# One shared ring of seven PSUM banks for attention score, probability and misc tiles

A Trainium2 kernel in raw Bass, reviewed for correctness before it was run.

## The reference

~~~python
import numpy as np
import jax
import jax.numpy as jnp
def _softmax(x, axis=-1):
    return jax.nn.softmax(x, axis=axis)
def _gelu(x):
    return jax.nn.gelu(x, approximate=True)
def _silu(x):
    return jax.nn.silu(x)
def _sigmoid(x):
    return jax.nn.sigmoid(x)
def _layernorm(x, axis=-1, eps=1e-05):
    m = jnp.mean(x, axis=axis, keepdims=True)
    v = jnp.var(x, axis=axis, keepdims=True)
    return (x - m) / jnp.sqrt(v + eps)
def _scatter_add(tgt, idx, src, axis=0):
    return tgt.at[idx].add(src)
def _segment_sum(src, seg, n):
    return jax.ops.segment_sum(src, seg, n)
kernel_name = 'mk_seq_preln_d1_jaxref_r4_bfd567'
def setup_inputs(seed: int=0):
    np.random.seed(seed)
    _w = jnp.asarray
    def _L0_attn_setup():
        import jax, jax.numpy as jnp
        import numpy as np
        EMBED = 512
        D_COMPR = 128
        D_ROPE = 128
        N_HEADS = 8
        HEAD_DIM = D_COMPR // N_HEADS
        B, S = (4, 512)
        def _lin(x, w, b):
            return jnp.einsum('bsi,oi->bso', x, w) + b
        def _rope_emb(seq_len):
            inv_freq = 1.0 / 10000.0 ** (jnp.arange(0, D_ROPE, 2, dtype=jnp.float32) / D_ROPE)
            t = jnp.arange(seq_len, dtype=jnp.float32)
            freqs = jnp.einsum('i,j->ij', t, inv_freq)
            return jnp.concatenate([freqs, freqs], axis=-1)
        def _apply_rope(x, emb):
            cos, sin = (jnp.cos(emb), jnp.sin(emb))
            x1, x2 = jnp.split(x, 2, axis=-1)
            rot = jnp.concatenate([-x2, x1], axis=-1)
            return x * cos + rot * sin
        key = jax.random.key(seed)
        ks = jax.random.split(key, 20)
        sc = 0.02
        inp = {'x': jax.random.normal(ks[0], (B, S, EMBED), dtype=jnp.float32)}
        def w(k, o, i):
            return jax.random.normal(k, (o, i), dtype=jnp.float32) * sc
        inp['CQ_w'] = w(ks[1], D_COMPR, EMBED)
        inp['CQ_b'] = jnp.zeros((D_COMPR,), jnp.float32)
        inp['CQC_w'] = w(ks[2], D_COMPR - D_ROPE, D_COMPR)
        inp['CQC_b'] = jnp.zeros((D_COMPR - D_ROPE,), jnp.float32)
        inp['CQR_w'] = w(ks[3], D_ROPE, EMBED)
        inp['CQR_b'] = jnp.zeros((D_ROPE,), jnp.float32)
        inp['CKV_w'] = w(ks[4], D_COMPR, EMBED)
        inp['CKV_b'] = jnp.zeros((D_COMPR,), jnp.float32)
        inp['CKR_w'] = w(ks[5], D_ROPE, EMBED)
        inp['CKR_b'] = jnp.zeros((D_ROPE,), jnp.float32)
        inp['CKC_w'] = w(ks[6], D_COMPR - D_ROPE, D_COMPR)
        inp['CKC_b'] = jnp.zeros((D_COMPR - D_ROPE,), jnp.float32)
        inp['CV_w'] = w(ks[7], D_COMPR, D_COMPR)
        inp['CV_b'] = jnp.zeros((D_COMPR,), jnp.float32)
        inp['OUT_w'] = w(ks[8], EMBED, D_COMPR)
        inp['OUT_b'] = jnp.zeros((EMBED,), jnp.float32)
        return inp
    _L0_attn_in = _L0_attn_setup()
    def _L0_ffn_setup():
        import jax, jax.numpy as jnp
        import numpy as np
        B, S, D = (2, 512, 512)
        E, H, TOP_K = (8, 352, 2)
        SH = 352
        ROUTED_SCALE = 2.5
        key = jax.random.key(seed)
        ks = jax.random.split(key, 8)
        std = 0.02
        return {'x': jax.random.normal(ks[0], (B, S, D), jnp.float32), 'gate_w': jax.random.normal(ks[1], (E, D), jnp.float32) * std, 'w1': jax.random.normal(ks[2], (E, D, H), jnp.float32) * std, 'w3': jax.random.normal(ks[3], (E, D, H), jnp.float32) * std, 'w2': jax.random.normal(ks[4], (E, H, D), jnp.float32) * std, 'sw1': jax.random.normal(ks[5], (D, SH), jnp.float32) * std, 'sw3': jax.random.normal(ks[6], (D, SH), jnp.float32) * std, 'sw2': jax.random.normal(ks[7], (SH, D), jnp.float32) * std}
    _L0_ffn_in = _L0_ffn_setup()
    _d = {'L0_attn_x': _L0_attn_in['x'], 'L0_attn_CQ_w': _L0_attn_in['CQ_w'], 'L0_attn_CQ_b': _L0_attn_in['CQ_b'], 'L0_attn_CQC_w': _L0_attn_in['CQC_w'], 'L0_attn_CQC_b': _L0_attn_in['CQC_b'], 'L0_attn_CQR_w': _L0_attn_in['CQR_w'], 'L0_attn_CQR_b': _L0_attn_in['CQR_b'], 'L0_attn_CKV_w': _L0_attn_in['CKV_w'], 'L0_attn_CKV_b': _L0_attn_in['CKV_b'], 'L0_attn_CKR_w': _L0_attn_in['CKR_w'], 'L0_attn_CKR_b': _L0_attn_in['CKR_b'], 'L0_attn_CKC_w': _L0_attn_in['CKC_w'], 'L0_attn_CKC_b': _L0_attn_in['CKC_b'], 'L0_attn_CV_w': _L0_attn_in['CV_w'], 'L0_attn_CV_b': _L0_attn_in['CV_b'], 'L0_attn_OUT_w': _L0_attn_in['OUT_w'], 'L0_attn_OUT_b': _L0_attn_in['OUT_b'], 'L0_ffn_gate_w': _L0_ffn_in['gate_w'], 'L0_ffn_w1': _L0_ffn_in['w1'], 'L0_ffn_w2': _L0_ffn_in['w2'], 'L0_ffn_w3': _L0_ffn_in['w3'], 'L0_ffn_sw1': _L0_ffn_in['sw1'], 'L0_ffn_sw2': _L0_ffn_in['sw2'], 'L0_ffn_sw3': _L0_ffn_in['sw3']}
    _x0 = _d['L0_attn_x']
    _d['L0_attn_x'] = jax.random.normal(jax.random.fold_in(jax.random.key(seed), 1), (2, 2048, 512), dtype=_x0.dtype)
    del _x0
    return _d
def reference(L0_attn_x, L0_attn_CQ_w, L0_attn_CQ_b, L0_attn_CQC_w, L0_attn_CQC_b, L0_attn_CQR_w, L0_attn_CQR_b, L0_attn_CKV_w, L0_attn_CKV_b, L0_attn_CKR_w, L0_attn_CKR_b, L0_attn_CKC_w, L0_attn_CKC_b, L0_attn_CV_w, L0_attn_CV_b, L0_attn_OUT_w, L0_attn_OUT_b, L0_ffn_gate_w, L0_ffn_w1, L0_ffn_w2, L0_ffn_w3, L0_ffn_sw1, L0_ffn_sw2, L0_ffn_sw3):
    def _L0_attn_ref(x, CQ_w, CQ_b, CQC_w, CQC_b, CQR_w, CQR_b, CKV_w, CKV_b, CKR_w, CKR_b, CKC_w, CKC_b, CV_w, CV_b, OUT_w, OUT_b):
        import jax, jax.numpy as jnp
        import numpy as np
        EMBED = 512
        D_COMPR = 128
        D_ROPE = 128
        N_HEADS = 8
        HEAD_DIM = D_COMPR // N_HEADS
        B, S = (4, 512)
        def _lin(x, w, b):
            return jnp.einsum('bsi,oi->bso', x, w) + b
        def _rope_emb(seq_len):
            inv_freq = 1.0 / 10000.0 ** (jnp.arange(0, D_ROPE, 2, dtype=jnp.float32) / D_ROPE)
            t = jnp.arange(seq_len, dtype=jnp.float32)
            freqs = jnp.einsum('i,j->ij', t, inv_freq)
            return jnp.concatenate([freqs, freqs], axis=-1)
        def _apply_rope(x, emb):
            cos, sin = (jnp.cos(emb), jnp.sin(emb))
            x1, x2 = jnp.split(x, 2, axis=-1)
            rot = jnp.concatenate([-x2, x1], axis=-1)
            return x * cos + rot * sin
        b, s, _ = x.shape
        gelu = lambda t: jax.nn.gelu(t, approximate=False)
        cq = gelu(_lin(x, CQ_w, CQ_b))
        cqc = _lin(cq, CQC_w, CQC_b)
        cqr = _lin(x, CQR_w, CQR_b)
        ckv = gelu(_lin(x, CKV_w, CKV_b))
        ckr = _lin(x, CKR_w, CKR_b)
        ckc = _lin(ckv, CKC_w, CKC_b)
        emb = _rope_emb(s)
        cqr = _apply_rope(cqr, emb)
        ckr = _apply_rope(ckr, emb)
        Q = gelu(jnp.concatenate([cqc, cqr], axis=-1))
        K = gelu(jnp.concatenate([ckc, ckr], axis=-1))
        V = _lin(ckv, CV_w, CV_b)
        Q = Q.reshape(b, s, N_HEADS, HEAD_DIM).transpose(0, 2, 1, 3)
        K = K.reshape(b, s, N_HEADS, HEAD_DIM).transpose(0, 2, 1, 3)
        V = V.reshape(b, s, N_HEADS, HEAD_DIM).transpose(0, 2, 1, 3)
        scale = 1.0 / np.sqrt(HEAD_DIM).astype(np.float32)
        scores = jnp.einsum('bhqd,bhkd->bhqk', Q, K) * scale
        causal = jnp.triu(jnp.ones((s, s), dtype=bool), k=1)
        scores = jnp.where(causal[None, None], -jnp.inf, scores)
        attn = jax.nn.softmax(scores, axis=-1)
        out = jnp.einsum('bhqk,bhkd->bhqd', attn, V)
        out = out.transpose(0, 2, 1, 3).reshape(b, s, D_COMPR)
        return _lin(out, OUT_w, OUT_b)
    def _L0_ffn_ref(x, gate_w, w1, w2, w3, sw1, sw2, sw3):
        import jax, jax.numpy as jnp
        import numpy as np
        B, S, D = (2, 512, 512)
        E, H, TOP_K = (8, 352, 2)
        SH = 352
        ROUTED_SCALE = 2.5
        b, s, d = x.shape
        xt = x.reshape(b * s, d)
        scores = jax.nn.sigmoid(xt @ gate_w.T)
        top_scores, top_idx = jax.lax.top_k(scores, TOP_K)
        top_scores = top_scores / (jnp.sum(top_scores, axis=-1, keepdims=True) + 1e-20)
        top_scores = top_scores * ROUTED_SCALE
        combine = jnp.sum(jax.nn.one_hot(top_idx, E, dtype=xt.dtype) * top_scores[..., None], axis=1)
        h = jnp.einsum('td,edh->eth', xt, w1)
        u = jnp.einsum('td,edh->eth', xt, w3)
        y = jnp.einsum('eth,ehd->etd', jax.nn.silu(h) * u, w2)
        routed = jnp.einsum('etd,te->td', y, combine)
        shared = jax.nn.silu(xt @ sw1) * (xt @ sw3) @ sw2
        return (routed + shared).reshape(b, s, d)
    x = L0_attn_x
    x = x + _L0_attn_ref(_layernorm(x, axis=-1), L0_attn_CQ_w, L0_attn_CQ_b, L0_attn_CQC_w, L0_attn_CQC_b, L0_attn_CQR_w, L0_attn_CQR_b, L0_attn_CKV_w, L0_attn_CKV_b, L0_attn_CKR_w, L0_attn_CKR_b, L0_attn_CKC_w, L0_attn_CKC_b, L0_attn_CV_w, L0_attn_CV_b, L0_attn_OUT_w, L0_attn_OUT_b)
    x = x + _L0_ffn_ref(_layernorm(x, axis=-1), L0_ffn_gate_w, L0_ffn_w1, L0_ffn_w2, L0_ffn_w3, L0_ffn_sw1, L0_ffn_sw2, L0_ffn_sw3)
    return x
_drawn_inputs = setup_inputs
def setup_inputs(seed=0):
    import zlib
    import numpy as np
    out = dict(_drawn_inputs(seed))
    spreads = {'L0_attn_CQ_b': (0.0, 0.1),
     'L0_attn_CQR_b': (0.0, 0.8),
     'L0_attn_CKV_b': (0.0, 0.8),
     'L0_attn_CKR_b': (0.0, 0.8),
     'L0_attn_CV_b': (0.0, 0.332),
     'L0_attn_OUT_b': (0.0, 0.1)}
    factors = {'L0_attn_CQR_w': 8.0, 'L0_attn_CKV_w': 8.0, 'L0_attn_CKR_w': 8.0, 'L0_attn_CV_w': 7.888}
    for name, (base, spread) in spreads.items():
        noise = np.random.default_rng([zlib.crc32(name.encode()), seed]).standard_normal(out[name].shape)
        drawn = base * np.exp(spread * noise) if base else spread * noise
        out[name] = jnp.asarray(drawn.astype(out[name].dtype))
    for name, factor in factors.items():
        out[name] = (out[name] * factor).astype(out[name].dtype)
    return out
~~~

## The kernel before

This version passed the check below.

Parts that the change does not touch are left out, as marked.

~~~python
import numpy as np
import concourse.bass as bass
from concourse import mybir
from contextlib import ExitStack
B, S, D = 2, 2048, 512
T = B * S
C = 128
NH, HD = 8, 16
E, H = 8, 352
TOP_K, ROUTED_SCALE = 2, 2.5
P = 128
DC = D // P
NT = T // P
TB = S // P
CH = 512
NCH = T // CH
CT = CH // P
QC = S // CH
HC = -(-H // P)
HP = HC * P
HL = H - (HC - 1) * P
G = 4
NG = NH // G
VW = 32
NB = TOP_K * T // P + E - 1
NU = B * NG
NA, NBK = 3, 3
TERMS = [(0, 0), (0, 1), (1, 0), (1, 1), (0, 2), (2, 0)]
KR = len(TERMS) * HD
KM = KR + 3
N_RC = 4
EPS = 1e-5
NEG = -1e30
fp32, bf16, fp16, i32 = mybir.dt.float32, mybir.dt.bfloat16, mybir.dt.float16, mybir.dt.int32
ALU = mybir.AluOpType
ACT = mybir.ActivationFunctionType
AX = mybir.AxisListType
CONST = {}
_at = 0
for _n, _w in (("ident", P), ("iota_p", P), ("iota_b", NB), ("rev8", NT * E), ("iota_be", NB * E),
               ("token", TOP_K * NT), ("spare_row", 1), ("den", P)):
    CONST[_n] = (_at, _at + _w)
    _at += _w
CONST_W = _at
CB = {n: (i * P, (i + 1) * P) for i, n in enumerate(("ident", "mask", "mask_t", "before", "ones"))}
def constants():
    c = np.zeros((P, CONST_W), np.float32)
    put = lambda n, v: c.__setitem__((slice(None), slice(*CONST[n])), v)
    put("ident", np.eye(P))
    put("iota_p", np.arange(P)[None])
    put("iota_b", np.arange(NB)[None])
    put("rev8", np.tile(E - np.arange(E), NT)[None])
    put("iota_be", np.repeat(np.arange(NB), E)[None])
    put("token", np.tile(np.arange(NT) * P, TOP_K)[None] + np.arange(P)[:, None] - T)
    put("spare_row", T + np.arange(P)[:, None])
    den = np.zeros((P, P), np.float32)
    for j in range(G):
        den[j * VW + HD, j * VW:(j + 1) * VW] = 1
    put("den", den)
    cb = np.zeros((P, 5 * P), np.float32)
    cb[:, 0:P] = np.eye(P)
    cb[:, P:2 * P] = np.where(np.arange(P)[None] > np.arange(P)[:, None], NEG, 0)
    cb[:, 2 * P:3 * P] = np.where(np.arange(P)[:, None] > np.arange(P)[None], NEG, 0)
    cb[:, 3 * P:4 * P] = np.arange(P)[:, None] < np.arange(P)[None]
    cb[:, 4 * P:5 * P] = 1
    inv = 1.0 / 10000.0 ** (np.arange(0, C, 2, dtype=np.float32) / np.float32(C))
    f = np.arange(S, dtype=np.float32)[None] * inv.astype(np.float32)[:, None]
    f = np.concatenate([f, f]).astype(np.float64)
    sin = np.sin(f)
# ... lines 70 to 80 left out
def attention_plan():
    chunks = [(u, c if u % 2 == 0 else QC - 1 - c) for u in range(NU) for c in range(QC)]
    a_items, b_items, size = [], [], []
    for n, (un, c) in enumerate(chunks):
# ... lines 85 to 91 left out
        for kt in range(last + 1):
# ... lines 93 to 99 left out
            if kt == 0 and n:
                b_items.append((0, ("OC", n - 1, *chunks[n - 1])))
    n = len(chunks) - 1
    b_items += [(0, ("PV", n, *chunks[n], (chunks[n][1] + 1) * CT - 1)), (0, ("OC", n, *chunks[n]))]
    to_rows, to_b, to_out = 2600, 5 * 1024, 1500
    lag = max(size) + to_b + to_rows
    plan, due = [], []
    done = {"a": 0, "b": 0}
    def emit(w, item, side):
        plan.append(item)
        done[side] += w
        while due and due[0][0] <= done["a"] + done["b"]:
            plan.append(due.pop(0)[1])
    def later(distance, item):
        due.append((done["a"] + done["b"] + distance, item))
        due.sort(key=lambda x: x[0])
    at = 0
    for w, item in b_items:
        while at < len(a_items) and done["a"] < done["b"] + lag:
            emit(*a_items[at], "a")
            n = a_items[at][1][1]
            at += 1
            if at == len(a_items) or a_items[at][1][1] != n:
                plan.append(("NP", n, *chunks[n]))
                later(to_rows, ("TR", n, *chunks[n]))
        emit(w, item, "b")
        if item[0] == "OC":
            later(to_out, ("OT", *item[1:]))
    plan += [x[1] for x in due]
    spread, left = [], []
    for x, item in enumerate(plan):
        if item[0] in ("TR", "OT"):
            spread += left
            left = []
        spread.append(item)
        if item[0] == "OT":
            left = [("RC", item[1], q) for q in range(N_RC)]
        elif left and item[0] == "A":
            spread.append(left.pop(0))
        if not any(y[0] == "A" for y in plan[x:]):
            spread += left
            left = []
    return chunks, spread + left
def program(nc, io):
    ctx = ExitStack()
    with ctx:
        sb = lambda name, shape, dt=fp32: ctx.enter_context(nc.sbuf_tensor(name, shape, dt))
        sem = lambda name: ctx.enter_context(nc.semaphore(name))
        dram = lambda name, shape, dt=fp32: nc.dram_tensor(name, shape, dt, kind="Internal").ap()
        qk_parts = dram("qk_parts", [2, 3, C, T], bf16)
        v_rows = dram("v_rows", [T, NH * VW])
        attn_cols = dram("attn_cols", [C, T])
        xn2_rows = dram("xn2_rows", [T + P, D])
        const = sb("const", [P, CONST_W])
        constb = sb("constb", [P, 5 * P], bf16)
        cf = lambda n: const[:, CONST[n][0]:CONST[n][1]]
        cbf = lambda n: constb[:, CB[n][0]:CB[n][1]]
        ident, identb = cf("ident"), cbf("ident")
        out_wt = sb("out_wt", [P, D])
        out_b = sb("out_b", [P, D])
# ... lines 160 to 168 left out
        def carve(words, dt=fp32):
            a = arena[:, cursor[0]:cursor[0] + words]
            cursor[0] += words
            assert cursor[0] <= sh_at
            return a if dt is fp32 else a.bitcast(dt)
        rope = carve(2 * S).rearrange("p (a n) -> p a n", a=2)
        x_in = [carve(CT * D).rearrange("p (t n) -> p t n", t=CT) for _ in range(2)]
        xn_t = [carve(DC * CH).rearrange("p (c n) -> p c n", c=DC) for _ in range(2)]
        gel = [carve(CH) for _ in range(3)]
        rot = [carve(CH) for _ in range(2)]
        rest, rest_k = carve(CH), carve(CH)
        parts = [carve(2 * 3 * CH // 2, bf16).rearrange("p (a b n) -> p a b n", a=2, b=3) for _ in range(2)]
        v_out = [carve(CT * NH * VW).rearrange("p (t h w) -> p t h w", t=CT, h=NH) for _ in range(2)]
        w_in = carve(3 * D).rearrange("p (a n) -> p a n", a=3)
# ... lines 183 to 199 left out
        PS = 2 * G
        probs = carve(PS * CH).rearrange("p (s n) -> p s n", s=PS)
        o_sb = [carve(CH) for _ in range(2)]
        n_sb = [carve(CH) for _ in range(2)]
        inv_den = carve(CH)
        assert cursor[0] <= beside
        b_proj = sb("b_proj", [P, 3])
# ... lines 207 to 210 left out
        N_NORM = 14
# ... lines 212 to 218 left out
        XR = 8
# ... lines 220 to 227 left out
        sel_b = sb("sel_b", [P, NT * E], bf16)
        GR = 4
        x1f, oh_at = x1[:, :, :].rearrange("p a n -> p (a n)"), 6 * NT * E
        oh_row = x1f[:, oh_at:oh_at + 2 * GR * P].rearrange("p (k r n) -> p k r n", k=2, r=GR)
        oh_at += 2 * GR * P
        oh_blk = x1f[:, oh_at:oh_at + 2 * GR * 2 * NB].rearrange("p (k r a n) -> p k r a n", k=2, r=GR, a=2)
        token_rel = sb("token_rel", [P, TOP_K * NT])
        w_slot = sb("w_slot", [P, NB])
        per_e = sb("per_e", [P, 5 * E])
        per_ei = sb("per_ei", [P, E], i32)
        per_s = sb("per_s", [P, 6 * NT])
        slot_f = sb("slot_f", [P, 3, TOP_K * NT])
        slot_t = sb("slot_t", [P, TOP_K * NT], i32)
        eid_f = sb("eid_f", [1, NB])
        psum = ctx.enter_context(nc.psum_tensor("psum", [P, 8, 512], fp32))
        m_bank = psum[0:3 * G, 7, 0:CH // 2].bitcast(bf16)
        s_c = sem("constants_loaded")
        s_cb = sem("bfloat16_constants_ready")
        s_pw = sem("projection_weights_loaded")
        N_PW = 11
        s_rld = sem("rope_loaded")
        s_wt, s_wte = sem("weights_transposed"), sem("weights_t_ready")
        s_x = [sem(f"x_loaded_{i}") for i in range(2)]
        s_ln = sem("ln_chain")
        s_xn = sem("xn_ready")
        s_xt, s_xte = sem("xn_transposed"), sem("xn_t_ready")
        s_pc, s_pq, s_pk = sem("kv_projected"), sem("q_projected"), sem("k_projected")
        s_gc = sem("kv_gelu_ready")
        s_vp = sem("v_projected")
        s_half = sem("rope_halves_ready")
        s_rope = sem("rope_ready")
        s_gel = sem("qk_gelu_ready")
        s_split = sem("split_chain")
        s_parts, s_parts_k, s_split_k = sem("q_parts_ready"), sem("k_parts_ready"), sem("k_split_chain")
        s_vout = sem("v_ready")
        s_vpad = sem("v_pad_set")
        s_pst = [sem(f"parts_stored_{i}") for i in range(2)]
        s_kone = sem("k_ones_set")
        s_stack = [sem(f"stacks_loaded_{g}") for g in range(NG)]
        N_STACK = 2 * len(TERMS)
        s_vld = [sem(f"values_loaded_{g}") for g in range(NG)]
        s_a, s_ar = sem("a_scores_ready"), sem("a_scores_used")
        s_npc, s_np = sem("max_chain"), sem("max_parts_ready")
        s_b, s_e = sem("b_scores_ready"), sem("probs_ready")
        s_pv = sem("pv_groups_done")
        s_oe = sem("chunk_output_copied")
        s_m, s_me = sem("misc_bank_ready"), sem("misc_bank_used")
        s_mld = [sem(f"max_rows_loaded_{i}") for i in range(2)]
        s_att = sem("attention_chunks_ready")
# ... lines 277 to 280 left out
        def pipe(tag):
            names = ("xg_ready", "xt", "xte", "up", "silu", "a", "at", "ate", "dn", "ye", "rows_0", "rows_1",
                     "stored_0", "stored_1")
            return {x: sem(f"{tag}_{x}") for x in names}
        sh, ro = pipe("shared"), pipe("routed")
        s_xr = [sem(f"x_row_loaded_{i}") for i in range(XR)]
        s_ac = [sem(f"attention_tile_loaded_{i}") for i in range(2)]
        s_op, s_x1 = sem("out_projected"), sem("x1_ready")
        s_fl = sem("front_chain")
        s_xns = [sem(f"xn2_stored_{i}") for i in range(2)]
        s_lg, s_sig = sem("logits_ready"), sem("sigmoid_ready")
        s_r = sem("route_chain")
        s_sel, s_cnt = sem("selected_ready"), sem("counts_ready")
        s_oh, s_ohp = sem("one_hot_ready"), sem("one_hot_used")
        s_idx = sem("indices_ready")
        s_cur, s_curs = sem("gather_indices_copied"), sem("scatter_indices_copied")
        chunks, plan = attention_plan()
        NS = len(chunks)
        n_a, n_b, n_pv = (sum(x[0] == w for x in plan) for w in ("A", "B", "PV"))
        misc = [x[:2] for x in plan if x[0] in ("TR", "OT")]
        N_MISC = len(misc)
        x_chunk = io["x"].rearrange("(n t p) d -> n p t d", t=CT, p=P)
        rows = lambda a, n: a[bass.ds(n * P, P), :]
        v_tiles = v_rows.rearrange("(t p) w -> p t w", p=P)
        used = lambda n, k: 8 * (n - k % 2)
        w1_rows, w3_rows, w2_rows = (io[w].rearrange("e r n -> (e r) n") for w in ("w1", "w3", "w2"))
        used_x = lambda n, k: 16 // XR * (n - k % XR)
        def wait_apart(eng, s, value):
            value = value if isinstance(value, int) else eng.to_reg(value)
            eng.wait_ge(s_c, 32)
            eng.wait_ge(s, value)
        block = ctx.enter_context(nc.Block())
        @block.sync
        def _(sp):
            sp.dma_start(const[:, :], io["const"]).then_inc(s_c, 16)
            sp.dma_start(constb_in, io["constb"]).then_inc(s_c, 16)
            for a, n in enumerate(("wq", "wk", "wc")):
                sp.dma_start(w_in[:, a, :], io[n]).then_inc(s_pw, 16)
            sp.dma_start(cv_w, io["wv"]).then_inc(s_pw, 16)
            sp.dma_start(out_w, io["wo"].rearrange("(c p) n -> p c n", p=P)).then_inc(s_pw, 16)
            sp.dma_start(gate_w[0:E, :], io["gate"]).then_inc(s_pw, 16)
            for a, n in enumerate(("bq", "bk", "bc")):
                sp.dma_start(b_proj[:, a:a + 1], io[n].rearrange("(p a) -> p a", a=1)).then_inc(s_pw, 16)
            sp.dma_start(b_v[:, :], io["bv"].rearrange("(a n) -> a n", a=1).broadcast_to([P, C])).then_inc(s_pw, 16)
# ... lines 325 to 329 left out
            def load_unit(u):
                b, g = u // NG, u % NG
                for which, stack in enumerate((stack_q[g], stack_k[g])):
                    for r, term in enumerate(TERMS):
                        src = qk_parts[which, term[which], g * G * HD:(g + 1) * G * HD, b * S:(b + 1) * S]
                        sp.dma_start(stack[r * HD:(r + 1) * HD, :, :],
# ... lines 336 to 342 left out
            def projections(n, k):
                if k < NCH - 2:
                    load_x(n + 2, k + 2)
                if k == NCH - 2:
                    for i in range(2):
                        sp.wait_ge(s_pst[i], 16 * 3 * (NCH - 2) // 2)
                    load_unit(0)
                sp.wait_ge(s_vout, n + 1)
                sp.dma_start(v_tiles[:, bass.ds(n * CT, CT)],
                             v_out[k % 2].rearrange("p t h w -> p t (h w)")).then_inc(s_pst[k % 2], 16)
# ... lines 353 to 365 left out
            for i in range(2):
                sp.wait_ge(s_pst[i], 16 * 3 * NCH // 2)
            for k in range(XR - 1):
                sp.dma_start(x1[:, k, :], rows(io["x"], k)).then_inc(s_xr[k], 16)
            load_values(0)
            load_unit(1)
            for item in plan:
                if item[0] == "TR":
                    _, n, u, c = item
                    sp.wait_ge(s_me, misc.index(("TR", n)) + 1)
                    sp.dma_start(stack_q[u % NG][KR:KM, :, c * CH:(c + 1) * CH],
                                 m_rows[n % 2][0:3 * G, :]).then_inc(s_mld[n % 2], 16)
                if item[0] == "OT":
                    _, n, u, c = item
# ... lines 380 to 400 left out
            def store_y(ss, dst, n, k):
                sp.wait_ge(ss["ye"], n + 1)
                sp.dma_start(rows(dst, n), y_sb[:, k % 2, :]).then_inc(ss[f"stored_{k % 2}"], 16)
            def load_expert(n, part):
                u13 = arena[:, bass.ds(n * (W13 * E // NT), W13)].rearrange("p (c n) -> p c n", c=DC)
                u2 = arena[:, bass.ds(n * (W2 * E // NT) + E * W13, W2)].rearrange("p (c n) -> p c n", c=HC)
                d, h = D * E // NT, H * E // NT
                room, rows_of = (
# ... lines 409 to 411 left out
                    (u2[0:HL, HC - 1, :], w2_rows[bass.ds(n * h + (HC - 1) * P, HL), :]))[part]
                sp.dma_start(room, rows_of).then_inc(s_w, 16)
            def shared(n, k):
                if k < NT - 3:
# ... lines 416 to 431 left out
        def _(pool):
# ... lines 433 to 457 left out
            for i in range(2):
                pool.wait_ge(s_pst[i], 16 * 3 * NCH // 2)
            for g in range(1, NG):
                nc.gpsimd.memset(stack_k[g][KR:KM], 1.0).then_inc(s_kone, 1)
# ... lines 462 to 499 left out
        def _(act):
# ... lines 501 to 516 left out
            def projections(n, k):
                act.wait_ge(s_pc, n + 1)
                if k >= 1:
                    act.wait_ge(s_vp, n)
                nc.scalar.activation(gel[2], psum[:, 6, :], ACT.Gelu, bias=b_proj[:, 2:3]).then_inc(s_gc, 1)
                if k < NCH - 1:
                    xt_copy(n + 1, k + 1)
                for a in range(2):
                    act.wait_ge(s_rope, 2 * n + a + 1)
                    if k >= 1:
                        act.wait_ge((s_parts, s_parts_k)[a], n)
                    nc.scalar.activation(gel[a], rot[a], ACT.Gelu).then_inc(s_gel, 1)
            xt_copy(0, 0)
            run_steps(act, NCH, projections)
            at_b = at_pv = 0
            for item in plan:
                if item[0] == "B":
                    _, n, un, c, kt, j = item
                    d = max(kt - c * CT, 0)
                    act.wait_ge(s_b, at_b + 1)
                    if at_b >= PS:
                        act.wait_ge(s_pv, at_b // G - 1)
                    nc.scalar.activation(probs[:, at_b % PS, d * P:], psum[:, NA + at_b % NBK, 0:CH - d * P], ACT.Exp,
                                         scale=float(HD) ** -0.5).then_inc(s_e, 1)
                    at_b += 1
                if item[0] == "PV":
                    at_pv += 1
                if item[0] == "OC":
                    n = item[1]
                    act.wait_ge(s_pv, at_pv)
                    if n >= 2:
                        act.wait_ge(s_att, n - 1)
                    nc.scalar.copy(o_sb[n % 2], psum[:, 6, :]).then_inc(s_oe, 1)
            act.wait_ge(s_pv, n_pv)
            act.wait_ge(s_att, NS)
            def experts(ss, count, u):
                def xt_copy(n, k):
                    act.wait_ge(ss["xt"], n + 1)
# ... lines 555 to 577 left out
            experts(ro, NB, 2)
        @block.tensor
        def _(pe):
            pe.wait_ge(s_c, 32)
            pe.wait_ge(s_pw, 16 * N_PW)
            for a in range(3):
                for c in range(DC):
                    i = nc.tensor.transpose(psum[:, a, c * P:(c + 1) * P], w_in[:, a, c * P:(c + 1) * P], ident)
                i.then_inc(s_wt, 1)
            for c in range(DC):
                i = nc.tensor.transpose(psum[:, 3, c * P:(c + 1) * P], out_w[:, c, :], ident)
            i.then_inc(s_wt, 1)
            nc.tensor.transpose(psum[:, 4, 0:C], cv_w, ident).then_inc(s_wt, 1)
            for c in range(DC):
                i = nc.tensor.transpose(psum[:, 4, C + c * E:C + (c + 1) * E], gate_w[0:E, c * P:(c + 1) * P], ident[0:E, 0:E])
            i.then_inc(s_wt, 1)
            def transposes(n, k):
# ... lines 595 to 597 left out
                for c in range(DC):
                    for t in range(CT):
                        i = nc.tensor.transpose(psum[:, c, t * P:(t + 1) * P], x_in[k % 2][:, t, c * P:(c + 1) * P], ident)
                i.then_inc(s_xt, 1)
            def projections(n, k):
                pe.wait_ge(s_xte, n + 1)
                for which, bank, done in ((2, 6, s_pc), (0, 4, s_pq), (1, 5, s_pk)):
                    if k >= 1 and which == 2:
                        pe.wait_ge(s_gc, n)
                    elif k >= 1:
                        pe.wait_ge(s_rope, 2 * n - 1 + which)
                    for c in range(DC):
                        i = nc.tensor.matmul(psum[:, bank, :], w_t[:, which, c, :], xn_t[k % 2][:, c, :],
                                             start=c == 0, stop=c == DC - 1)
                    i.then_inc(done, 1)
                if k < NCH - 1:
                    transposes(n + 1, k + 1)
                pe.wait_ge(s_gc, n + 1)
                if k >= 1:
                    pe.wait_ge(s_vout, n)
                for t in range(CT):
                    i = nc.tensor.matmul(psum[:, 7, t * P:(t + 1) * P], gel[2][:, t * P:(t + 1) * P], cv_t, start=True, stop=True)
                i.then_inc(s_vp, 1)
            pe.wait_ge(s_wte, 6)
            transposes(0, 0)
            run_steps(pe, NCH, projections)
            pe.wait_ge(s_cb, 1)
            pe.wait_ge(s_xte, NCH)
            at_a = at_b = at_pv = at_m = 0
            for item in plan:
                if item[0] == "A":
                    _, n, un, c, i, j, u = item
                    g = un % NG
                    if i == j == u == 0:
                        pe.wait_ge(s_stack[g], (un // NG + 1) * (16 * N_STACK))
                    qt = c * CT + i
                    if at_a >= NA:
                        pe.wait_ge(s_ar, at_a - NA + 1)
                    bank = at_a % NA
                    k0 = CH * u
                    w = min(CH, (qt + 1) * P - k0)
                    diagonal = u == c
                    ins = nc.tensor.matmul(psum[:, bank, 0:w], stack_q[g][0:KR, j, qt * P:(qt + 1) * P],
                                           stack_k[g][0:KR, j, k0:k0 + w], start=True, stop=not diagonal)
                    if diagonal:
                        ins = nc.tensor.matmul(psum[:, bank, w - P:w], identb, cbf("mask"), start=False, stop=True)
                    ins.then_inc(s_a, 1)
                    at_a += 1
                if item[0] == "B":
                    _, n, un, c, kt, j = item
                    g = un % NG
                    if at_b == 0:
                        pe.wait_ge(s_kone, NG)
                    if kt == j == 0:
                        pe.wait_ge(s_mld[n % 2], 16 * (n // 2 + 1))
                    d = max(kt - c * CT, 0)
                    if at_b >= NBK:
                        pe.wait_ge(s_e, at_b - NBK + 1)
                    bank = NA + at_b % NBK
                    diagonal = kt >= c * CT
                    ins = nc.tensor.matmul(psum[:, bank, 0:CH - d * P], stack_k[g][0:KM, j, kt * P:(kt + 1) * P],
                                           stack_q[g][0:KM, j, c * CH + d * P:(c + 1) * CH], start=True, stop=not diagonal)
                    if diagonal:
                        ins = nc.tensor.matmul(psum[:, bank, 0:P], identb, cbf("mask_t"), start=False, stop=True)
                    ins.then_inc(s_b, 1)
                    at_b += 1
                if item[0] == "PV":
                    _, n, un, c, kt = item
                    g = un % NG
                    last = (c + 1) * CT - 1
                    d = max(kt - c * CT, 0)
                    if kt == 0 and n >= 1:
                        pe.wait_ge(s_oe, n)
                    if kt == 0 and n % QC == 0:
                        pe.wait_ge(s_vld[g], 16 * (un // NG + 1))
                    pe.wait_ge(s_e, (at_pv + 1) * G)
                    for j in range(G):
                        ins = nc.tensor.matmul(psum[VW * j:VW * (j + 1), 6, d * P:], v_sb[g][:, kt, j, :],
                                               probs[:, (at_pv * G + j) % PS, d * P:], start=kt == 0, stop=kt == last)
                    ins.then_inc(s_pv, 1)
                    at_pv += 1
                if item[0] in ("TR", "OT"):
                    n = item[1]
                    if at_m == 0:
                        pe.wait_ge(s_vout, NCH)
                        pe.wait_ge(s_rope, 2 * NCH)
                    if at_m >= 1:
                        pe.wait_ge(s_me, at_m)
                    at_m += 1
                if item[0] == "TR":
                    pe.wait_ge(s_np, n + 1)
                    for i in range(CT):
                        ins = nc.tensor.transpose(m_bank[:, i * P:(i + 1) * P], m_parts[n % 2][:, i * 3 * G:(i + 1) * 3 * G], identb)
                    ins.then_inc(s_m, 1)
                if item[0] == "OT":
                    pe.wait_ge(s_oe, n + 1)
                    nc.tensor.matmul(psum[:, 7, :], cf("den"), o_sb[n % 2], start=True, stop=True).then_inc(s_m, 1)
            pe.wait_ge(s_ar, n_a)
            pe.wait_ge(s_e, n_b)
            pe.wait_ge(s_oe, NS)
            pe.wait_ge(s_me, N_MISC)
            def experts(ss, count, shared, u):
                def front(n, k):
                    pe.wait_ge(s_ac[k % 2], used(n, k) + 16)
                    if k >= 1:
                        pe.wait_ge(s_x1, n)
                    nc.tensor.matmul(psum[:, 7, :], attn_cur[:, k % 2, :], out_wt[:, :], start=True, stop=True).then_inc(s_op, 1)
                def xt(n, k):
                    if shared:
                        pe.wait_ge(ss["xg_ready"], n + 1)
                    else:
                        pe.wait_ge(ss[f"rows_{k % 2}"], used(n, k) + 16)
                    if k >= 1:
                        pe.wait_ge(ss["xte"], n)
                    for c in range(DC):
                        i = nc.tensor.transpose(psum[:, 0, c * P:(c + 1) * P], xg[:, k % 2, c * P:(c + 1) * P], ident)
                    i.then_inc(ss["xt"], 1)
                def at(n, k):
# ... lines 716 to 718 left out
                    for c in range(HC):
                        i = nc.tensor.transpose(psum[:, 5, c * P:(c + 1) * P], act_sb[:, k % 2, c * P:(c + 1) * P], ident)
                    i.then_inc(ss["at"], 1)
                def up(n, k, e):
                    pe.wait_ge(ss["xte"], n + 1)
                    if k >= 2:
                        pe.wait_ge(ss["a"], n - 1)
                        if shared:
                            pe.wait_ge(s_lg, n - 1)
                    for q, bank in enumerate((1, 3)):
                        for c in range(DC):
                            if shared:
                                rhs = sh13[:, c, (0, H + E)[q]:(H + E, 2 * H + E)[q]]
                            else:
                                rhs = w13[:, bass.ds(e, 1), c, q * H:(q + 1) * H].rearrange("p a n -> p (a n)")
                            w = H + E if shared and q == 0 else H
                            i = nc.tensor.matmul(psum[:, bank + k % 2, 0:w], xg_t[:, k % 2, c, :], rhs, start=c == 0, stop=c == DC - 1)
                    i.then_inc(ss["up"], 1)
# ... lines 737 to 767 left out
            nc.tensor.matmul(psum[:, 7, 0:NT * E], cbf("before"), sel_b[:, :], start=True, stop=True)
            nc.tensor.matmul(psum[:, 7, NT * E:], cbf("ones"), sel_b[:, :], start=True, stop=True).then_inc(s_cnt, 1)
            def one_hot(n, k):
                pe.wait_ge(s_oh, n + 1)
# ... lines 772 to 780 left out
        def _(dve):
            def link(ins, s, value):
                ins.then_inc(s, 1)
                dve.wait_ge(s, value)
            def norm_stats(tiles, s, at):
# ... lines 786 to 810 left out
            def projections(n, k):
                if k < NCH - 1:
                    norm(n + 1, k + 1)
                at = bass.ds(n % QC * CH, CH)
                half = C // 2
                for a, (bank, done) in enumerate(((4, s_pq), (5, s_pk))):
                    dve.wait_ge(done, n + 1)
                    if a == 1:
                        dve.wait_ge(s_rope, 2 * n + 1)
                    elif k >= 1:
                        dve.wait_ge(s_parts, n)
                    if k >= 1:
                        dve.wait_ge(s_gel, 2 * n - 1 + a)
                    nc.vector.scalar_tensor_tensor(rot[a], psum[:, bank, :], b_proj[:, a:a + 1], rope[:, 0, at], ALU.add, ALU.mult)
                    nc.vector.scalar_tensor_tensor(rest[0:half, :], psum[half:C, bank, :], b_proj[half:C, a:a + 1],
                                                   rope[half:C, 1, at], ALU.add, ALU.mult)
                    link(nc.vector.scalar_tensor_tensor(rest[half:C, :], psum[0:half, bank, :], b_proj[0:half, a:a + 1],
                                                        rope[0:half, 1, at], ALU.add, ALU.mult), s_half, 2 * n + a + 1)
                    nc.vector.tensor_tensor(rot[a], rot[a], rest, ALU.add).then_inc(s_rope, 1)
                dve.wait_ge(s_vp, n + 1)
                if k >= 2:
                    dve.wait_ge(s_pst[k % 2], 3 * used(n, k))
                for t in range(CT):
                    i = nc.vector.tensor_tensor(v_out[k % 2][:, t, :, 0:HD],
                                                psum[:, 7, t * P:(t + 1) * P].rearrange("p (h w) -> p h w", h=NH),
                                                b_v[:, :].rearrange("p (h w) -> p h w", h=NH), ALU.add)
                i.then_inc(s_vout, 1)
                dve.wait_ge(s_gel, 2 * n + 1)
                dve.wait_ge(s_rope, 2 * n + 2)
                pt = parts[k % 2]
                link(nc.vector.tensor_copy(pt[:, 0, 0, :], gel[0]), s_split, 3 * n + 1)
                link(nc.vector.tensor_tensor(rest, gel[0], pt[:, 0, 0, :], ALU.subtract), s_split, 3 * n + 2)
                link(nc.vector.tensor_copy(pt[:, 0, 1, :], rest), s_split, 3 * n + 3)
                nc.vector.tensor_tensor(pt[:, 0, 2, :], rest, pt[:, 0, 1, :], ALU.subtract).then_inc(s_parts, 1)
            dve.wait_ge(s_c, 32)
            nc.vector.tensor_copy(constb[:, :], constb_in).then_inc(s_cb, 1)
            dve.wait_ge(s_pw, 16 * N_PW)
            dve.wait_ge(s_vpad, 4)
            norm(0, 0)
            dve.wait_ge(s_rld, 16)
            run_steps(dve, NCH, projections)
            at_a = at_m = links = 0
            n_links = 4 * NS
            for item in plan:
                if item[0] == "A":
                    _, n, un, c, i, j, u = item
                    w = min(CH, (c * CT + i + 1) * P - CH * u)
                    dve.wait_ge(s_a, at_a + 1)
                    nc.vector.tensor_reduce(m_raw[:, n % 2, u, i, j:j + 1], psum[:, at_a % NA, 0:w], AX.X, ALU.max).then_inc(s_ar, 1)
                    at_a += 1
                if item[0] == "NP":
                    _, n, un, c = item
                    dve.wait_ge(s_ar, at_a)
                    raw = m_raw[:, n % 2, 0:c + 1].rearrange("p u i j -> p i j u")
                    mp = m_parts[n % 2].rearrange("p (i a j) -> p a i j", a=3, j=G)
                    at = links
                    link(nc.vector.tensor_reduce(m_neg, raw, AX.X, ALU.max), s_npc, at + 1)
                    link(nc.vector.tensor_scalar(mp[:, 0], m_neg, -1.0, None, ALU.mult), s_npc, at + 2)
                    link(nc.vector.scalar_tensor_tensor(m_rest, m_neg, -1.0, mp[:, 0], ALU.mult, ALU.subtract), s_npc, at + 3)
                    link(nc.vector.tensor_copy(mp[:, 1], m_rest), s_npc, at + 4)
                    nc.vector.tensor_tensor(mp[:, 2], m_rest, mp[:, 1], ALU.subtract).then_inc(s_np, 1)
                    links += 4
                if item[0] in ("TR", "OT"):
                    at_m += 1
                if item[0] == "TR":
                    n = item[1]
                    dve.wait_ge(s_m, at_m)
                    if n >= 2:
                        dve.wait_ge(s_mld[n % 2], 16 * (n // 2))
                    nc.vector.tensor_copy(m_rows[n % 2][0:3 * G, :], m_bank).then_inc(s_me, 1)
                if item[0] == "RC":
                    _, n, q = item
                    if q == 0:
                        dve.wait_ge(s_m, at_m)
                        if n >= 1:
                            dve.wait_ge(s_att, n)
                    part = slice(q * CH // N_RC, (q + 1) * CH // N_RC)
                    ins = nc.vector.reciprocal(inv_den[:, part], psum[:, 7, part])
                    if q == N_RC - 1:
                        link(ins, s_me, at_m)
                        if n >= 2:
                            dve.wait_ge(s_ast[n % 2], 16 * G * (n // 2))
                        nc.vector.tensor_tensor(n_sb[n % 2], o_sb[n % 2], inv_den, ALU.mult).then_inc(s_att, 1)
            dve.wait_ge(s_att, NS)
            for i in range(2):
                dve.wait_ge(s_mld[i], 16 * NS // 2)
                dve.wait_ge(s_ast[i], 16 * G * NS // 2)
            dve.wait_ge(s_zero, 1)
            dve.wait_ge(s_spare, 32)
            def experts(ss, count, shared, u):
                def front(n, k):
                    row = x1[:, k % XR, :]
                    dve.wait_ge(s_op, n + 1)
# ... lines 904 to 920 left out
                def y(n, k):
# ... lines 922 to 924 left out
                    if shared:
                        i = nc.vector.tensor_tensor(y_sb[:, k % 2, :], x1[:, k % XR, :], psum[:, 6, :], ALU.add)
                    else:
                        i = nc.vector.tensor_scalar(y_sb[:, k % 2, :], psum[:, 6, :], w_slot[:, bass.ds(n, 1)], None, ALU.mult)
                    i.then_inc(ss["ye"], 1)
                def step(n, k):
# ... lines 931 to 943 left out
            r_at = [0]
            def step(ins):
                r_at[0] += 1
                link(ins, s_r, r_at[0])
# ... lines 948 to 1012 left out
            nc.vector.tensor_copy(w_slot[:, :], psum[:, 0, NB:2 * NB])
            nc.vector.tensor_scalar(idx_i[:, :], psum[:, 0, 0:NB], cf("spare_row"), None, ALU.add).then_inc(s_idx, 1)
            experts(ro, NB, False, 2)
_INS = {"L0_attn_x": "x", "L0_attn_CQR_w": "wq", "L0_attn_CQR_b": "bq", "L0_attn_CKR_w": "wk", "L0_attn_CKR_b": "bk",
# ... lines 1017 to 1019 left out
def kernel(**inputs):
# ... lines 1021 to 1026 left out
    io = {n: nc.dram_tensor(f"in_{n}", a.shape, mybir.dt.from_np(a.dtype), kind="ExternalInput").ap() for n, a in arrays.items()}
    io["out"] = nc.dram_tensor("out_rows", [T + P, D], fp32, kind="ExternalOutput").ap()
# ... lines 1029 to 1032 left out
~~~

## The change

The attention phase used to split PSUM into three banks for max-pass scores (A), three for probability scores (B) and bank 7 for the row transposes and denominator products (TR, OT). This version hands all of them banks from one ring, `RING = (0, 1, 2, 3, 4, 5, 7)`, in plan order. `bank_order` works out each item's bank and its previous holder at build time. The tensor engine then waits only for that holder's release (`s_ar`, `s_e` or `s_me`), so it can run up to seven tiles ahead whatever their kind.

~~~diff
--- before.py
+++ after.py
@@ -23,9 +23,9 @@
 NG = NH // G
 VW = 32
 NB = TOP_K * T // P + E - 1
 NU = B * NG
-NA, NBK = 3, 3
+RING = (0, 1, 2, 3, 4, 5, 7)
 TERMS = [(0, 0), (0, 1), (1, 0), (1, 1), (0, 2), (2, 0)]
 KR = len(TERMS) * HD
 KM = KR + 3
 N_RC = 4
@@ -139,8 +139,20 @@
         if not any(y[0] == "A" for y in plan[x:]):
             spread += left
             left = []
     return chunks, spread + left
+def bank_order(plan):
+    seen, room, history = {"A": 0, "B": 0, "M": 0}, [], []
+    for item in plan:
+        kind = {"A": "A", "B": "B", "TR": "M", "OT": "M"}.get(item[0])
+        if kind is None:
+            room.append(None)
+            continue
+        at = len(history)
+        room.append((RING[at % len(RING)], history[at - len(RING)] if at >= len(RING) else None))
+        seen[kind] += 1
+        history.append((kind, seen[kind]))
+    return room
 def program(nc, io):
     ctx = ExitStack()
     with ctx:
         sb = lambda name, shape, dt=fp32: ctx.enter_context(nc.sbuf_tensor(name, shape, dt))
@@ -239,9 +251,9 @@
         slot_f = sb("slot_f", [P, 3, TOP_K * NT])
         slot_t = sb("slot_t", [P, TOP_K * NT], i32)
         eid_f = sb("eid_f", [1, NB])
         psum = ctx.enter_context(nc.psum_tensor("psum", [P, 8, 512], fp32))
-        m_bank = psum[0:3 * G, 7, 0:CH // 2].bitcast(bf16)
+        m_bank = lambda bank: psum[0:3 * G, bank, 0:CH // 2].bitcast(bf16)
         s_c = sem("constants_loaded")
         s_cb = sem("bfloat16_constants_ready")
         s_pw = sem("projection_weights_loaded")
         N_PW = 11
@@ -294,8 +306,10 @@
         s_oh, s_ohp = sem("one_hot_ready"), sem("one_hot_used")
         s_idx = sem("indices_ready")
         s_cur, s_curs = sem("gather_indices_copied"), sem("scatter_indices_copied")
         chunks, plan = attention_plan()
+        room = bank_order(plan)
+        released = {"A": s_ar, "B": s_e, "M": s_me}
         NS = len(chunks)
         n_a, n_b, n_pv = (sum(x[0] == w for x in plan) for w in ("A", "B", "PV"))
         misc = [x[:2] for x in plan if x[0] in ("TR", "OT")]
         N_MISC = len(misc)
@@ -528,16 +542,16 @@
                     nc.scalar.activation(gel[a], rot[a], ACT.Gelu).then_inc(s_gel, 1)
             xt_copy(0, 0)
             run_steps(act, NCH, projections)
             at_b = at_pv = 0
-            for item in plan:
+            for at, item in enumerate(plan):
                 if item[0] == "B":
                     _, n, un, c, kt, j = item
                     d = max(kt - c * CT, 0)
                     act.wait_ge(s_b, at_b + 1)
                     if at_b >= PS:
                         act.wait_ge(s_pv, at_b // G - 1)
-                    nc.scalar.activation(probs[:, at_b % PS, d * P:], psum[:, NA + at_b % NBK, 0:CH - d * P], ACT.Exp,
+                    nc.scalar.activation(probs[:, at_b % PS, d * P:], psum[:, room[at][0], 0:CH - d * P], ACT.Exp,
                                          scale=float(HD) ** -0.5).then_inc(s_e, 1)
                     at_b += 1
                 if item[0] == "PV":
                     at_pv += 1
@@ -622,19 +636,23 @@
             transposes(0, 0)
             run_steps(pe, NCH, projections)
             pe.wait_ge(s_cb, 1)
             pe.wait_ge(s_xte, NCH)
-            at_a = at_b = at_pv = at_m = 0
-            for item in plan:
+            at_a = at_b = at_pv = 0
+            for at, item in enumerate(plan):
+                if room[at]:
+                    bank, before = room[at]
+                    if before is None and bank in (4, 7):
+                        pe.wait_ge(s_vout, NCH)
+                        pe.wait_ge(s_rope, 2 * NCH)
+                    if before:
+                        pe.wait_ge(released[before[0]], before[1])
                 if item[0] == "A":
                     _, n, un, c, i, j, u = item
                     g = un % NG
                     if i == j == u == 0:
                         pe.wait_ge(s_stack[g], (un // NG + 1) * (16 * N_STACK))
                     qt = c * CT + i
-                    if at_a >= NA:
-                        pe.wait_ge(s_ar, at_a - NA + 1)
-                    bank = at_a % NA
                     k0 = CH * u
                     w = min(CH, (qt + 1) * P - k0)
                     diagonal = u == c
                     ins = nc.tensor.matmul(psum[:, bank, 0:w], stack_q[g][0:KR, j, qt * P:(qt + 1) * P],
@@ -650,11 +668,8 @@
                         pe.wait_ge(s_kone, NG)
                     if kt == j == 0:
                         pe.wait_ge(s_mld[n % 2], 16 * (n // 2 + 1))
                     d = max(kt - c * CT, 0)
-                    if at_b >= NBK:
-                        pe.wait_ge(s_e, at_b - NBK + 1)
-                    bank = NA + at_b % NBK
                     diagonal = kt >= c * CT
                     ins = nc.tensor.matmul(psum[:, bank, 0:CH - d * P], stack_k[g][0:KM, j, kt * P:(kt + 1) * P],
                                            stack_q[g][0:KM, j, c * CH + d * P:(c + 1) * CH], start=True, stop=not diagonal)
                     if diagonal:
@@ -675,24 +690,17 @@
                         ins = nc.tensor.matmul(psum[VW * j:VW * (j + 1), 6, d * P:], v_sb[g][:, kt, j, :],
                                                probs[:, (at_pv * G + j) % PS, d * P:], start=kt == 0, stop=kt == last)
                     ins.then_inc(s_pv, 1)
                     at_pv += 1
-                if item[0] in ("TR", "OT"):
-                    n = item[1]
-                    if at_m == 0:
-                        pe.wait_ge(s_vout, NCH)
-                        pe.wait_ge(s_rope, 2 * NCH)
-                    if at_m >= 1:
-                        pe.wait_ge(s_me, at_m)
-                    at_m += 1
+                n = item[1]
                 if item[0] == "TR":
                     pe.wait_ge(s_np, n + 1)
                     for i in range(CT):
-                        ins = nc.tensor.transpose(m_bank[:, i * P:(i + 1) * P], m_parts[n % 2][:, i * 3 * G:(i + 1) * 3 * G], identb)
+                        ins = nc.tensor.transpose(m_bank(bank)[:, i * P:(i + 1) * P], m_parts[n % 2][:, i * 3 * G:(i + 1) * 3 * G], identb)
                     ins.then_inc(s_m, 1)
                 if item[0] == "OT":
                     pe.wait_ge(s_oe, n + 1)
-                    nc.tensor.matmul(psum[:, 7, :], cf("den"), o_sb[n % 2], start=True, stop=True).then_inc(s_m, 1)
+                    nc.tensor.matmul(psum[:, bank, :], cf("den"), o_sb[n % 2], start=True, stop=True).then_inc(s_m, 1)
             pe.wait_ge(s_ar, n_a)
             pe.wait_ge(s_e, n_b)
             pe.wait_ge(s_oe, NS)
             pe.wait_ge(s_me, N_MISC)
@@ -850,14 +858,14 @@
             dve.wait_ge(s_rld, 16)
             run_steps(dve, NCH, projections)
             at_a = at_m = links = 0
             n_links = 4 * NS
-            for item in plan:
+            for place, item in enumerate(plan):
                 if item[0] == "A":
                     _, n, un, c, i, j, u = item
                     w = min(CH, (c * CT + i + 1) * P - CH * u)
                     dve.wait_ge(s_a, at_a + 1)
-                    nc.vector.tensor_reduce(m_raw[:, n % 2, u, i, j:j + 1], psum[:, at_a % NA, 0:w], AX.X, ALU.max).then_inc(s_ar, 1)
+                    nc.vector.tensor_reduce(m_raw[:, n % 2, u, i, j:j + 1], psum[:, room[place][0], 0:w], AX.X, ALU.max).then_inc(s_ar, 1)
                     at_a += 1
                 if item[0] == "NP":
                     _, n, un, c = item
                     dve.wait_ge(s_ar, at_a)
@@ -871,22 +879,23 @@
                     nc.vector.tensor_tensor(mp[:, 2], m_rest, mp[:, 1], ALU.subtract).then_inc(s_np, 1)
                     links += 4
                 if item[0] in ("TR", "OT"):
                     at_m += 1
+                    bank = room[place][0]
                 if item[0] == "TR":
                     n = item[1]
                     dve.wait_ge(s_m, at_m)
                     if n >= 2:
                         dve.wait_ge(s_mld[n % 2], 16 * (n // 2))
-                    nc.vector.tensor_copy(m_rows[n % 2][0:3 * G, :], m_bank).then_inc(s_me, 1)
+                    nc.vector.tensor_copy(m_rows[n % 2][0:3 * G, :], m_bank(bank)).then_inc(s_me, 1)
                 if item[0] == "RC":
                     _, n, q = item
                     if q == 0:
                         dve.wait_ge(s_m, at_m)
                         if n >= 1:
                             dve.wait_ge(s_att, n)
                     part = slice(q * CH // N_RC, (q + 1) * CH // N_RC)
-                    ins = nc.vector.reciprocal(inv_den[:, part], psum[:, 7, part])
+                    ins = nc.vector.reciprocal(inv_den[:, part], psum[:, bank, part])
                     if q == N_RC - 1:
                         link(ins, s_me, at_m)
                         if n >= 2:
                             dve.wait_ge(s_ast[n % 2], 16 * G * (n // 2))
~~~

## The check

The check is the build for the chip, then a run in the instruction-level simulator with its race detector on. The run must end, and the outputs must be finite and agree with the reference within bounds. The ways it can end:

A. it passes
B. a data race: two accesses to the same memory (SBUF, PSUM or DRAM) that nothing orders, a PSUM bank conflict among them
C. a semaphore race: a wait that different increments can meet, or an increment or clear that is not ordered with a wait and can change what the wait sees
D. deadlock or hang: instructions wait on each other for ever, whether the build finds the cycle, the simulator stops, or the run times out
E. NaN or inf turns up in an output or on the way
F. wrong values: finite, but they differ from the reference by more than the check allows
G. a read of memory that was never written or still holds another tile's data, or an access out of bounds
H. the build refuses the kernel: no space, an operand or instruction that the hardware rules do not allow, or a check of the builder such as low-precision accumulation
I. the chip stops the program with an error

## The review, before the run

**Ring bookkeeping.** `bank_order` walks the same `plan` as every engine that uses the banks. `seen` counts A, B and M separately, which matches one `s_ar` per reduce, one `s_e` per exp and one `s_me` per TR copy or last RC. RC items get `None`, and DVE carries `bank` from the last TR/OT. That is right because leftover RCs are flushed before the next TR/OT. Safe.

**First use of banks.** Banks 0–3 follow `pe.wait_ge(s_xte, NCH)`. Bank 4 waits for `s_vout` and `s_rope`. Bank 5 comes after 4 in PE order, and bank 7 repeats the wait. Bank 6 stays with PV. Safe.

**Bank sharing and accumulation.** Each tile starts with `start=True` or a transpose. The PSUM page of the Trainium skill says that a start flag clears the written-bits of the whole bank, but a bank has only one holder at a time. The mask matmul follows inside the same group. Reads cover only written columns. Safe.

**Misc buffers.** PE no longer waits for the previous misc item. `m_parts[n % 2]` is still protected because DVE passes `s_m` at TR n before NP n+2. `o_sb` is protected through `s_att`. Safe.

**B release.** The exp of a B tile needs `s_pv >= at_b // G - 1`. Assuming the hidden plan lines put PV one key tile behind B, those PVs come earlier in PE order. No cycle.

**A release.** DVE reduces A tiles in plan order. Its other waits look back in the plan, apart from the case below.

**OT release: least trusted.** An OT bank is released by `link(ins, s_me, at_m)` only at `q == N_RC - 1`. The plan does not put the four RCs right behind the OT. `elif left and item[0] == "A": spread.append(left.pop(0))` puts one after each later A, so the last follows the fourth A. On DVE that A's reduce first waits for `s_a`, which PE must post.

PE now blocks at the seventh ring item after the OT, in `pe.wait_ge(released[before[0]], before[1])`, until that `s_me`. Safety therefore needs four A items among the six ring items after every OT. Only a flush before a TR/OT, or no A being left, relaxes that.

The merge emits A while `done["a"] < done["b"] + lag`. Both sides have 16(c+1) tiles per chunk, so with column-count weights 512-wide tiles alternate: A B A B A B A. The fourth A is then item +7 and wants the OT's own bank. PE waits for `s_me`; DVE waits at that A for `s_a` before it can run the fourth RC. If B comes first, item +7 is a B and the fourth A is at +8, which is no better.

**Numbers,** assuming column weights, A order i, j, u, and OC after the first four B tiles of the next chunk (the lines that build the items are not shown). `lag` = 29696 + 5120 + 2600 = 37416.
- OT 0: the A side is in chunk 3, i=0. A 128-wide diagonal tile puts two A together, giving A B A B A A. The fourth A is at +6, so this one just escapes.
- OT 1: `done["b"]` is about 21500 and A is in chunk 3, i=2, with widths 512, 512, 512, 384. The next items are A B A B A B A, so the fourth A is at +7. This is a cycle.

Other weights would move the phase, but about a dozen OTs have A items still to come. Each needs more than the average three in six.

The old code escaped this: bank 7 was awaited only by the next TR/OT, and the leftover RCs were flushed before it. A tiles had their own banks.

ACT stops as well, since no new B arrives. The run stops without a wrong value being produced.

Chances: A 6%, B 2%, C 1%, D 88%, E 0.5%, F 1%, G 0.5%, H 0.5%, I 0.5%.

Forecast: D

## The result

The version deadlocked.

~~~text
DeadlockException: Deadlock detected!
simulate(): machine quiescent with 52 timeline(s) still parked — deadlock:
  core 0 I-10395: parked on SemWait { wait: SyncWait { sync_type: semaphore, id: 133, ant_name: Some("a_scores_ready"), wait_mode: sem_ge_imm, wait_value: Some(142), wait_reg: None }, receive_overhead_ns: 7 }
  core 0 I-10396: parked on DeviceAcquire { device: Engine { engine: DVE, component: WAIT_STAGE }, role: OTHER, parts: DeviceParts { mask: 65535, mode: 0 } }
  core 0 I-10398: parked on DeviceAcquire { device: Engine { engine: DVE, component: WAIT_STAGE }, role: OTHER, parts: DeviceParts { mask: 65535, mode: 0 } }
  core 0 I-10400: parked on DeviceAcquire { device: Engine { engine: DVE, component: WAIT_STAGE }, role: OTHER, parts: DeviceParts { mask: 65535, mode: 0 } }
  core 0 I-10402: parked on DeviceAcquire { device: Engine { engine: DVE, component: WAIT_STAGE }, role: OTHER, parts: DeviceParts { mask: 65535, mode: 0 } }
  core 0 I-10404: parked on DeviceAcquire { device: Engine { engine: DVE, component: WAIT_STAGE }, role: OTHER, parts: DeviceParts { mask: 65535, mode: 0 } }
  core 0 I-10406: parked on DeviceAcquire { device: Engine { engine: DVE, component: WAIT_STAGE }, role: OTHER, parts: DeviceParts { mask: 65535, mode: 0 } }
  core 0 I-10408: parked on DeviceAcquire { device: Engine { engine: DVE, component: WAIT_STAGE }, role: OTHER, parts: DeviceParts { mask: 65535, mode: 0 } }
  core 0 I-10410: parked on DeviceAcquire { device: Engine { engine: DVE, component: WAIT_STAGE }, role: OTHER, parts: DeviceParts { mask: 65535, mode: 0 } }
  core 0 I-10418: parked on DeviceAcquire { device: Engine { engine: DVE, component: ISSUE_QUEUE }, role: OTHER, parts: DeviceParts { mask: 65535, mode: 0 } }
  core 0 I-1386: parked on SemWait { wait: SyncWait { sync_type: semaphore, id: 137, ant_name: Some("b_scores_ready"), wait_mode: sem_ge_imm, wait_value: Some(58), wait_reg: None }, receive_overhead_ns: 4 }
  core 0 I-216: parked on SemWait { wait: SyncWait { sync_type: semaphore, id: 145, ant_name: Some("attention_chunks_ready"), wait_mode: sem_ge_imm, wait_value: Some(2), wait_reg: None }, receive_overhead_ns: 0 }
  core 0 I-4371: parked on DeviceAcquire { device: Engine { engine: PE, component: WAIT_STAGE }, role: OTHER, parts: DeviceParts { mask: 65535, mode: 0 } }
  core 0 I-4371: parked on SemWait { wait: SyncWait { sync_type: semaphore, id: 142, ant_name: Some("misc_bank_used"), wait_mode: sem_ge_imm, wait_value: Some(5), wait_reg: None }, receive_overhead_ns: 29 
~~~

## The repair

A later version passed the same check. Against the failing version:

~~~diff
--- before.py
+++ after.py
@@ -128,19 +128,19 @@
     plan += [x[1] for x in due]
     spread, left = [], []
     for x, item in enumerate(plan):
         if item[0] in ("TR", "OT"):
             spread += left
             left = []
         spread.append(item)
         if item[0] == "OT":
             left = [("RC", item[1], q) for q in range(N_RC)]
-        elif left and item[0] == "A":
+        elif left and item[0] in ("A", "B"):
             spread.append(left.pop(0))
         if not any(y[0] == "A" for y in plan[x:]):
             spread += left
             left = []
     return chunks, spread + left
 def bank_order(plan):
     seen, room, history = {"A": 0, "B": 0, "M": 0}, [], []
     for item in plan:
         kind = {"A": "A", "B": "B", "TR": "M", "OT": "M"}.get(item[0])
~~~

## Why

The fault lies between one new wait and a plan rule that the change left alone.

The new wait is on the tensor engine: `pe.wait_ge(released[before[0]], before[1])`. When the previous holder of the bank is a TR or OT, it waits for `s_me` at the seventh ring item after that holder.

The old rule is in `attention_plan`: `elif left and item[0] == "A": spread.append(left.pop(0))`. It puts one reciprocal part (RC) after each later A. An OT bank is released only at `q == N_RC - 1`, by `link(ins, s_me, at_m)`, so its release follows the fourth A after the OT, unless the flush before a TR or OT, or the end of the A items, places the parts earlier.

The code orders of the two engines are these.
- PE: the OT matmul, six ring items, the wait for `s_me` at item +7, and then item +7 and everything behind it.
- DVE: RCs behind the first A items, the reduce of the fourth A with its `dve.wait_ge(s_a, at_a + 1)`, and then the fourth RC, which raises `s_me`.

If fewer than four of the six items are A, and neither a TR or OT up to item +7 nor the end of the A items flushes the RCs, the fourth A stands at or behind item +7 on PE. PE then waits for an RC that stands behind that A on DVE, and DVE waits for an A that stands behind PE's wait.

The message shows both ends: `misc_bank_used` at 5 and `a_scores_ready` at 142. Chunk c has 16(c+1) A tiles and as many B tiles, and unit 0 takes c = 0 to 3. A tiles therefore end at 16, 48, 96 and 160, so A 142 is the 46th of chunk 3. B tiles end at 16, 48 and 96, so the awaited B 58 is the tenth of chunk 2.

With A still in chunk 3, only TR 0, 1 and 2 can have been placed. With B in chunk 2, only OT 0 and 1 can. Those are five misc items in all.

The fifth cannot be a TR, because a TR's copy stands at its own place in the DVE order and no later A comes before it. It is OT 1, which agrees with the party parked on `attention_chunks_ready` at 2.

So the six items after OT 1 held at most three A tiles, and A 142 stood at or behind item +7. The wait on `b_scores_ready` at 58 follows from the same stall, since PE issues no further B tile.

Before the change, PE's plan loop awaited bank 7 only at the next TR or OT, and `spread += left` placed the remaining RCs ahead of that item. A tiles had three banks of their own, so PE did not need the OT's release to reach the A tiles that its RCs followed.

The repair is one line: `elif left and item[0] in ("A", "B"):`. An RC now follows each A or B while any are left, so the fourth follows ring item +4 at the latest, or comes earlier by the flush before a TR or OT. DVE has no wait in its loop for a B item, and any A among those four is issued by PE before item +7. The release therefore no longer stands behind an item that PE issues after its wait.

This cures the cycle and hides nothing. RC items get `None` in `bank_order`, so every ring place and release count stays as it was. The first-use guard for banks 4 and 7, the `m_bank` lambda and the bank lookups on ACT and DVE are unchanged in the version that passed.

The evidence does not settle whether PE stood at A 142 or at B 58. Either closes the cycle. It also does not show whether later OTs would have stuck, because the run ended at this one.

## On a chip

Yes, by the code: PE and DVE each wait on a semaphore that only a later instruction of the other raises. The Trainium skill's "Debugging Trainium Hangs" names an unsatisfiable set of semaphore waits as a cause of kernel hangs, and such an execute ends in a timeout. No chip run is shown.

## The review in hindsight

The review named both the cause and the letter. The deciding step was to ask where the release of an OT bank stands in the DVE order. It found that `link(ins, s_me, at_m)` belongs to the fourth RC, that each RC needs another A, and that PE blocks seven ring items later. From that came the condition it tested: four A items among the six after every OT.

It predicted OT 1 as the first to fail, with "A is in chunk 3, i=2". The tool's A 142 is the 46th tile of chunk 3, which is i = 2 in the order i, j, u that the review assumed. It also said that OT 0 would escape and that ACT would stop for want of B tiles, and the message fits both.

The weights and the item order were assumed, because the lines that build the items are not shown, and the review marked them so. Its remark that "about a dozen OTs have A items still to come" was not counted out and no run tests it. The forecast did not depend on it.

## What to carry to other kernels

When separate buffer pools are merged into one ring, find for each kind of item the instruction that frees its slot and place that instruction in its own engine's order. A release deferred behind later work that the producing engine must itself issue cannot come in time unless that work stands before the ring item that takes the slot again. Count it in ring items on the producing engine, at every place in the schedule, because an average mix can pass at the first use and stick at the second. A delay that was harmless while its buffer was private needs a fresh check once the buffer is shared.
